# A change to a kernel

A Trainium2 kernel in raw Bass. Each change is traced through the code before it is run; then its result is given, and at the end why.

## The inputs

From the reference program:

~~~python
kernel_name = 'mk_xattn_ffn_d4_seqx_r8_9ecff3'
~~~

The reference program's inputs, by name, type and shape:

~~~text
x: float32 [16, 64, 128]
ctx_1024: float32 [16, 64, 128]
fside_1x16xSxS2_0: float32 [1, 16, 64, 64]
mask_BxS2_if0: int32 [16, 64]
mask_Bx1xSxS2_ik1: int32 [16, 1, 64, 64]
L0_xattn_Wq: float32 [128, 128]
L0_xattn_bq: float32 [128]
L0_xattn_Wk: float32 [128, 128]
L0_xattn_bk: float32 [128]
L0_xattn_Wv: float32 [128, 128]
L0_xattn_bv: float32 [128]
L0_xattn_Wo: float32 [128, 128]
L0_xattn_bo: float32 [128]
L0_ffn_gate_w: float32 [128, 8]
L0_ffn_gate_b: float32 [8]
L0_ffn_rw1: float32 [8, 128, 256]
L0_ffn_rb1: float32 [8, 256]
L0_ffn_rw2: float32 [8, 128, 256]
L0_ffn_rb2: float32 [8, 256]
L0_ffn_rw3: float32 [8, 256, 128]
L0_ffn_rb3: float32 [8, 128]
L0_ffn_sw1: float32 [2, 128, 256]
L0_ffn_sb1: float32 [2, 256]
L0_ffn_sw2: float32 [2, 128, 256]
L0_ffn_sb2: float32 [2, 256]
L0_ffn_sw3: float32 [2, 256, 128]
L0_ffn_sb3: float32 [2, 128]
L1_xattn_wqg: float32 [128]
L1_xattn_bqg: float32 [128]
L1_xattn_wkg: float32 [128]
L1_xattn_bkg: float32 [128]
L1_xattn_wvg: float32 [128]
L1_xattn_bvg: float32 [128]
L1_xattn_wql: float32 [128]
L1_xattn_bql: float32 [128]
L1_xattn_wkl: float32 [128]
L1_xattn_bkl: float32 [128]
L1_xattn_wvl: float32 [128]
L1_xattn_bvl: float32 [128]
L1_xattn_wp: float32 [128]
L1_xattn_bp: float32 [128]
L1_ffn_weight_q: int8 [128, 128]
L1_ffn_weight_scale: float32 [128]
L1_ffn_bias: float32 [128]
L2_xattn_Wk: float32 [128, 128]
L2_xattn_bk: float32 [128]
L2_xattn_Wv: float32 [128, 128]
L2_xattn_bv: float32 [128]
L2_xattn_Wq: float32 [128, 128]
L2_xattn_bq: float32 [128]
L2_xattn_Woff: float32 [80, 128]
L2_xattn_boff: float32 [80]
L2_xattn_Wo: float32 [128, 128]
L2_xattn_bo: float32 [128]
L2_ffn_scores: float32 [512, 8]
L2_ffn_expert_weights: float32 [512, 2]
L2_ffn_expert_indices: int32 [512, 2]
L2_ffn_w1: float32 [8, 128, 512]
L2_ffn_w2: float32 [8, 512, 128]
L2_ffn_bias: float32 [128]
L3_xattn_W_q: float32 [128, 128]
L3_xattn_b_q: float32 [128]
L3_xattn_W_k: float32 [128, 128]
L3_xattn_b_k: float32 [128]
L3_xattn_W_v: float32 [128, 128]
L3_xattn_b_v: float32 [128]
L3_xattn_W_o: float32 [128, 128]
L3_xattn_b_o: float32 [128]
L3_ffn_w_gate: float32 [384, 128]
L3_ffn_w_up: float32 [384, 128]
L3_ffn_w_down: float32 [128, 384]
~~~

## The kernel

This version passes the check below. Parts that the changes do not touch are left out, as marked.

~~~python
from contextlib import ExitStack
import numpy as np
import concourse.bass as bass
from concourse import mybir
P = 128
B, S, D = 16, 64, 128
T = B * S
NT = T // P
H, HD = 16, 8
NK = 5
NE, NSH, TOPK, FH = 8, 2, 2, 256
T2 = 512
# ... lines 13 to 21 left out
ROWS = ["L0_xattn_bv", "L0_xattn_bo", "L1_xattn_wqg", "L1_xattn_wql", "L1_xattn_bqg", "L1_xattn_bql",
# ... lines 23 to 27 left out
NC_EXP = len(COLS)
MATS = ["L0_xattn_Wq", "L0_xattn_Wk", "L0_xattn_Wv", "L0_xattn_Wo",
        "L2_xattn_Wk", "L2_xattn_Wv", "L2_xattn_Wq", "L2_xattn_Wo",
        "L3_xattn_W_q", "L3_xattn_W_k", "L3_xattn_W_v", "L3_xattn_W_o"]
NQ = NE + NSH
C_ID = 0
C_HM = C_ID + P
C_NEGM = C_HM + 4
C_REF = C_NEGM + 1
C_IOTA = C_REF + S
C_ONES = C_IOTA + NE
C_END = C_ONES + 64
# ... lines 40 to 49 left out
    for par in range(2):
        for h2 in range(2):
# ... lines 52 to 63 left out
def over(ap, axis, n):
    wide = ap.unsqueeze(axis)
    shape = list(wide.shape)
    shape[axis] = n
    return wide.broadcast_to(shape)
def build(nc, A, out):
    ctx = ExitStack()
    with ctx:
        def sb(name, shape, dt=F32):
            return ctx.enter_context(nc.sbuf_tensor(name, shape, dt))
        def sem(name):
            return ctx.enter_context(nc.semaphore(name))
        V, G, PE, AC = nc.vector, nc.gpsimd, nc.tensor, nc.scalar
        const = sb("const", [P, C_END])
        rows = sb("rows", [P, len(ROWS), D])
        cols = sb("cols", [P, NC_EXP + 4 * NQ + 2])
        mats = sb("mats", [P, len(MATS), D])
        woff = sb("woff", [P, 2, S])
        x_tm = sb("x_tm", [P, NT, D])
        h_tm = sb("h_tm", [P, NT, D])
        h_fm = sb("h_fm", [P, T])
        ctx_fm = sb("ctx_fm", [P, T])
        ctx_tm = sb("ctx_tm", [P, NT, D])
# ... lines 87 to 91 left out
        arena = sb("arena", [P, 10240])
        weights = sb("weights", [P, 8192])
        ps = ctx.enter_context(nc.psum_tensor("ps", [P, 8, 512], F32))
        def row(name):
            return rows[:, ROWS.index(name), :]
        def col(name):
            i = COLS.index(name)
            return cols[:, i:i + 1]
        def mat(name):
            return mats[:, MATS.index(name), :]
        ident = const[:, C_ID:C_ID + P]
        dve_chain, pool_chain = sem("dve_chain"), sem("pool_chain")
        chained = {"dve": 0, "pool": 0}
        def dve_link(ins):
            chained["dve"] += 1
            ins.then_inc(dve_chain, 1)
            V.wait_ge(dve_chain, chained["dve"])
        def dve_mark(ins):
            chained["dve"] += 1
            ins.then_inc(dve_chain, 1)
            return chained["dve"]
        def pool_link(ins):
# ... lines 114 to 121 stand in the diff
        b3 = sb("b3", [NQ, D])
        gate_w = sb("gate_w", [P, NE])
        gate_b = sb("gate_b", [P, NE])
        w1 = weights[:, 0:NQ * FH].rearrange("p (e h) -> p e h", e=NQ)
        w2 = weights[:, NQ * FH:2 * NQ * FH].rearrange("p (e h) -> p e h", e=NQ)
        w3 = weights[:, 2 * NQ * FH:3 * NQ * FH].rearrange("p (e k d) -> p e k d", e=NQ, k=2)
        block = ctx.enter_context(nc.Block())
        first_mats = 4
# ... lines 130 to 156 stand in the diff
        shift_ready, h_first, h_rest = sem("shift"), sem("h_first"), sem("h_rest")
        shift = sb("shift", [P, NT])
# ... lines 159 to 173 stand in the diff
                    ins = V.bn_aggr(mv[:, j, :], stats[:, j, :])
                dve_link(ins)
                V.tensor_scalar(rstd[:], mv[:, :, 1], EPS, None, ALU.add).then_inc(stat_ready, 1)
                dve.wait_ge(std_ready, n + 1)
# ... lines 178 to 180 left out
                for j in range(ON_DVE):
                    ins = V.tensor_scalar(h_tm[:, j, :], x_tm[:, j, :], mv[:, j, 0:1], rstd[:, j:j + 1],
                                          ALU.subtract, ALU.mult)
                    if j == 3:
                        ins.then_inc(h_first, 1)
# ... lines 186 to 191 stand in the diff
                for j in range(ON_DVE, NT):
# ... lines 193 to 198 stand in the diff
                        AC.activation(h_fm[:, 512 * k:512 * k + 512], ps[:, 4 + k, :], ACT.Copy)\
                            .then_inc(hf_ready, 1)
            if feature_major:
                @block.tensor
                def _(pe):
                    if n == 0:
                        pe.wait_ge(const_in, 16)
# ... lines 206 to 218 left out
        def wait_h_tm(eng):
            eng.wait_ge(h_first, n_sub[0])
            eng.wait_ge(h_rest, 2 * n_sub[0])
        def wait_h_fm(eng, half=1):
            eng.wait_ge(hf_ready, 2 * n_fm[0] - 1 + half)
        k_fm = sb("k_fm", [P, T])
        q_fm = sb("q_fm", [P, T])
        o_fm = sb("o_fm", [P, T])
        SCALE = 1.0 / float(np.sqrt(np.float32(HD)))
        kx = kexp[:].rearrange("p (b h k) -> p b h k", b=B, h=4)
        vx = v4[:].rearrange("p (b c m) -> p b c m", b=B, c=8)
        l2buf = sb("l2buf", [P, 8192])
        bqs = sb("bqs", [P, 2])
        bias = arena[:, 8192:9216]
        masks = arena[:, 9216:9728].bitcast(I32).rearrange("p (j k) -> p j k", j=NT)
# ... lines 234 to 240 stand in the diff
            v_ps, v_sb, vx_ready, bq_ok = s("v_ps"), s("v_sb"), s("vx"), s("bq")
            vdup = work[:, 0:2048].rearrange("p (i b e) -> p i b e", i=4, b=4)
            nb = len(banks)
            def guard(t, width, scratch):
# ... lines 245 to 254 left out
            def expand_keys(dve):
                dve.wait_ge(k_sb, 2)
                for k in range(2):
                    src = over(k_fm[:, 512 * k:512 * k + 512].rearrange("p (b k) -> p b k", b=8), 2, 4)
                    hm = over(over(const[:, C_HM:C_HM + 4], 2, S), 1, 8)
                    ins = V.tensor_tensor(kx[:, 8 * k:8 * k + 8], src, hm, ALU.mult)
                ins.then_inc(kx_ready, 1)
            def evacuate(dve, g):
                dve.wait_ge(rows_in, 16)
                dve.wait_ge(v_ps, g + 1)
                V.tensor_tensor(vdup[:, g], ps[:, banks[g % nb], :].rearrange("p (b e) -> p b e", b=4),
                                over(row(bv), 1, 4), ALU.add).then_inc(v_sb, 1)
            def guard_values(dve, half):
                dve.wait_ge(v_sb, 4)
                guard(vdup[:, 2 * half:2 * half + 2].rearrange("p i b e -> p (i b e)"), 1024, work[:, 2048:5120])
                if half == 1:
                    V.sem_inc(v_sb, 1)
            def guard_keys(dve):
                dve.wait_ge(k_sb, 2)
                guard(k_fm[:], T, work[:, 2048:5120])
            def spread_values(act, parts=range(4)):
                act.wait_ge(v_sb, 5 if masked else 4)
                act.wait_ge(cleared, V4_CLEAR_AGAIN if masked else V4_CLEAR)
                for part in parts:
                    h2, par = part // 2, part % 2
                    r = slice(64 * h2, 64 * h2 + 64)
                    c0 = (par * 2 + h2) * HD
                    for g in range(4):
                        src = vdup[r, g].rearrange("p b (c h d) -> p b c h d", c=4, h=4)[:, :, :, par * 2 + h2, :]
                        dst = vx[r, 4 * g:4 * g + 4].rearrange("p b (c t) m -> p b c t m", t=2)[:, :, :, par, c0:c0 + HD]
                        ins = AC.activation(dst, src, ACT.Copy)
                    ins.then_inc(vx_ready, 1)
            @block.tensor
            def _(pe):
                ready(pe)
                if layer == "L0":
                    pe.wait_ge(ctxf_in, 16)
                    pe.wait_ge(mats0_in, 16)
                else:
                    pe.wait_ge(mats_in, 32)
                for k in range(0 if keys else 2):
                    PE.matmul(ps[:, 6 + k, :], mat(wk), ctx_fm[:, 512 * k:512 * k + 512],
                              start=True, stop=True).then_inc(k_ps, 1)
                if not keys:
                    pe.wait_ge(k_sb, 2)
                for g in range(4):
                    if g >= nb:
                        pe.wait_ge(v_sb, g - nb + 1)
                    for b in range(4):
                        for h2 in range(2):
                            ins = PE.matmul(ps[64 * h2:64 * h2 + 64, banks[g % nb], 128 * b:128 * b + 128],
                                            ctx_fm[:, (4 * g + b) * S:(4 * g + b + 1) * S], mat(wv),
                                            start=True, stop=True)
                    ins.then_inc(v_ps, 1)
            @block.scalar
            def _(act):
                ready(act)
                act.wait_ge(cols_in, 16)
                for k in range(0 if keys else 2):
# ... lines 314 to 323 stand in the diff
                dve.wait_ge(const_in, 16)
# ... lines 325 to 385 stand in the diff
                        if g >= 2:
                            pe.wait_ge(sc_ready, 4 * t + g - 1)
                        for b in range(2):
                            ins = PE.matmul(ps[64 * b:64 * b + 64, 2 * (t % 2) + g % 2, 256 * (g // 2):256 * (g // 2) + 256],
                                            q_fm[32 * g:32 * g + 32, t * P + 64 * b:t * P + 64 * b + 64],
                                            kx[32 * g:32 * g + 32, 2 * t + b].rearrange("p h k -> p (h k)"),
                                            start=True, stop=True)
# ... lines 393 to 398 stand in the diff
                        for c in range(4):
                            ins = PE.transpose(ps[:, 4 + k, 128 * c:128 * c + 128],
                                               prob[j % 3][:, (4 * k + c) * 128:(4 * k + c + 1) * 128], ident)
                        ins.then_inc(ptT_ready, 1)
                def weigh_values(j):
                    pe.wait_ge(pt_ready, 2 * j + 2)
                    if j == 0:
                        pe.wait_ge(vx_ready, 4)
# ... lines 407 to 419 left out
                for t in range(NT + 3):
# ... lines 421 to 428 left out
                    if 0 <= t - 3 < NT:
                        j = t - 3
                        pe.wait_ge(of_ready, j + 1)
                        if j >= 1:
                            pe.wait_ge(y_added, j)
# ... lines 434 to 436 left out
            def _(act):
                for t in range(NT + 2):
                    if t < NT:
                        act.wait_ge(sub_ready, t + 1)
                        AC.activation(prob[t % 3], prob[t % 3], ACT.Exp).then_inc(exp_ready, 1)
# ... lines 442 to 449 left out
            if masked:
                @block.gpsimd
                def _(pool):
                    wait_h_tm(pool)
                    pool.wait_ge(rows_in, 16)
                    pool_link(G.tensor_tensor(x_tm[:], x_tm[:], over(row(bo), 1, NT), ALU.add))
                    for j in range(NT):
                        pool.wait_ge(mx_ready, j + 1)
                        pr3 = prob[j % 3].rearrange("p (h k) -> p h k", h=H)
                        G.tensor_tensor(pr3, pr3, over(mx[:, j % 2], 2, S), ALU.subtract).then_inc(sub_ready, 1)
            @block.vector
            def _(dve):
                if masked:
                    dve.wait_ge(bm_ready, NT)
                for t in range(NT + 5):
                    if t < NT:
                        pr = prob[t % 3].rearrange("p (g h k) -> p g h k", g=4, h=4)
# ... lines 467 to 498 left out
                    if 0 <= t - 3 < NT:
                        j = t - 3
                        dve.wait_ge(o_ready, j + 1)
                        if masked:
                            dve_link(V.tensor_scalar(rb, ps[:, 6, 128:256], 1.0, None, ALU.max))
                            V.reciprocal(rb, rb).then_inc(rb_ready, 1)
                        else:
                            V.reciprocal(rb, ps[:, 6, 128:256]).then_inc(rb_ready, 1)
                        dve.wait_ge(rb_ready, j + 1)
# ... lines 508 to 513 stand in the diff
                        dve.wait_ge(y_added, t - 4)
# ... lines 515 to 522 stand in the diff
            lg_ps, gates_ok, gT_ps, gT_ok = s("logits"), s("gates"), s("gatesT"), s("gatesT_sb")
            shifted, powered = s("less_max"), s("exp")
            by_ps = s("bias_ps")
            up_ps, silu_ok, glu_ok, y_ps, y_added = s("up_ps"), s("silu"), s("glu"), s("y_ps"), s("y_added")
            lin_ps = s("lin_ps")
            lg = arena[:, 0:64].rearrange("p (j e) -> p j e", j=NT)
            pr = arena[:, 64:128].rearrange("p (j e) -> p j e", j=NT)
            t1 = arena[:, 128:192].rearrange("p (j e) -> p j e", j=NT)
            t2 = arena[:, 192:256].rearrange("p (j e) -> p j e", j=NT)
            first = arena[:, 256:320].rearrange("p (j e) -> p j e", j=NT)
            m8 = arena[:, 320:328]
            back = arena[:, 328:336]
            gates = arena[:, 336:336 + NT * NQ].rearrange("p (j e) -> p j e", j=NT)
# ... lines 536 to 578 stand in the diff
                dve_link(V.tensor_tensor(first, first, pr, ALU.mult))
                V.tensor_tensor(gates[:, :, 0:NE], lg, first, ALU.add).then_inc(gates_ok, 1)
            @block.tensor
# ... lines 582 to 587 stand in the diff
                            pe.wait_ge(silu_ok, 2 * (u - 1) + k + 1)
                        PE.matmul(ps[:, k, :], w1[:, e, P * k:P * k + P], h_fm[:, t], start=True, stop=True)\
                            .then_inc(up_ps, 1)
                    for k in range(2):
                        if u >= 1:
                            pe.wait_ge(glu_ok, 2 * (u - 1) + k + 1)
                        PE.matmul(ps[:, 2 + k, :], w2[:, e, P * k:P * k + P], h_fm[:, t], start=True, stop=True)\
                            .then_inc(lin_ps, 1)
                def down(u):
                    e, half = units[u]
                    pe.wait_ge(glu_ok, 2 * u + 2)
                    if u >= 2:
                        pe.wait_ge(y_added, u - 1)
                    for t in range(4):
                        for k in range(2):
# ... lines 603 to 614 stand in the diff
                                ins = PE.transpose(ps[0:NQ, 6 + k, P * j:P * j + P], gates[:, 4 * k + j, :], ident)
                            ins.then_inc(gT_ps, 1)
                        pe.wait_ge(gT_ok, 2)
                        for k in range(2):
                            for j in range(4):
                                ins = PE.matmul(ps[:, 6 + k, P * j:P * j + P],
# ... lines 621 to 624 left out
            def _(act):
                for u, (e, half) in enumerate(units):
                    for k in range(2):
                        act.wait_ge(up_ps, 2 * u + k + 1)
                        if u >= 1:
# ... lines 630 to 643 stand in the diff
                    for t in range(4):
                        j = 4 * half + t
                        ins = V.scalar_tensor_tensor(out=x_tm[:, j], in0=ps[:, 4 + u % 2, P * t:P * t + P],
                                                     scalar=gates[:, j, e:e + 1], in1=x_tm[:, j],
                                                     op0=ALU.mult, op1=ALU.add)
                    ins.then_inc(y_added, 1)
                for u, (e, half) in enumerate(units):
                    for k in range(2):
                        dve.wait_ge(lin_ps, 2 * u + k + 1)
                        dve.wait_ge(silu_ok, 2 * u + k + 1)
                        if u >= 2:
# ... lines 655 to 668 stand in the diff
                all_stats(range(4))
                accumulate(len(units) - 1)
                dve.wait_ge(y_added, len(units))
                all_stats(range(4, NT))
                V.sem_inc(x_done, 1)
        wn = sb("wn", [P, 9, P])
        wT = sb("wT", [P, 9, P])
        halves_done = sem("halves_done")
        ffn3_in, scales_ok, wq_ok, wT_ps, wT_ok = (sem("ffn3_in"), sem("scales"), sem("ffn3_w"), sem("ffn3_wT_ps"),
                                                    sem("ffn3_wT"))
# ... lines 679 to 681 left out
        def _(sp):
            for i, name in enumerate(("w_gate", "w_up")):
                sp.dma_start(wn[:, 3 * i:3 * i + 3, :], A[name].rearrange("(c p) i -> p c i", p=P)).then_inc(ffn3_in, 16)
            sp.dma_start(wn[:, 6:9, :], A["w_down"].rearrange("p (c i) -> p c i", c=3)).then_inc(ffn3_in, 16)
# ... lines 686 to 695 left out
        def _(pool):
            pool.wait_ge(scales_ok, 1)
            pool_link(G.tensor_tensor(blocks, blocks, over(winv[:], 2, 32), ALU.mult))
            pool_link(G.tensor_scalar(blocks, blocks, MAGIC, -MAGIC, ALU.add, ALU.add))
            G.tensor_tensor(blocks, blocks, over(wsc[:], 2, 32), ALU.mult).then_inc(wq_ok, 1)
# ... lines 701 to 703 left out
        mask_in, picks_in, picks_ok = sem("mask_in"), sem("picks_in"), sem("picks_ok")
        kv_ps, kv_ok = sem("def_kv_ps"), sem("def_kv")
        kv = kexp[:].rearrange("p (j h v b d) -> p j h v b d", j=NT, h=H, v=2, b=2)
        @block.sync
        def _(sp):
            sp.dma_start(l2buf[:, 0:26 * P], A["picks"]).then_inc(picks_in, 16)
            for b in range(2):
                sp.dma_start(mask_sb[S * b:S * b + S],
                             A["mask"].rearrange("(j b) s -> b j s", b=2)[b].partition_broadcast(S)).then_inc(mask_in, 16)
# ... lines 713 to 715 left out
        kg_ok, vg_ok = sem("chan_k"), sem("chan_v")
        @block.gpsimd
        def _(pool):
            pool.wait_ge(picks_in, 16)
            G.tensor_copy(picks_b[:].rearrange("p a b -> p (a b)"), l2buf[:, 0:26 * P]).then_inc(picks_ok, 1)
            pool.wait_ge(x_done, 1)
            G.memset(kexp[:], 0.0).then_inc(cleared, 1)
            pool.wait_ge(picks_ok, 1)
            G.memset(l2buf[:, 0:4096], 0.0).then_inc(cleared, 1)
            pool.wait_ge(ctxt_in, 16)
            pool.wait_ge(rows_in, 16)
# ... lines 727 to 733 left out
        def _(act):
            act.wait_ge(cols_in, 16)
            act.wait_ge(ctxf_in, 16)
            for i, name in enumerate(("g", "l")):
                AC.activation(va[:, i], ctx_fm[:], ACT.Identity, bias=col(f"L1_xattn_bv{name}"),
                              scale=col(f"L1_xattn_wv{name}")).then_inc(vg_ok, 1)
# ... lines 740 to 756 left out
        def keys_values_l2_blocks(act, banks):
            act.wait_ge(cleared, KV_CLEAR)
            for bank in banks:
                act.wait_ge(kv_ps, bank + 1)
                for b in range(2):
                    r = slice(S * b, S * b + S)
                    for v in range(2):
                        src = ps[r, 6 + bank % 2, :].rearrange("p (j v h d) -> p j v h d", j=2, v=2, h=H)[:, :, v]
                        ins = AC.activation(kv[r, 2 * bank:2 * bank + 2, :, v, b, :], src, ACT.Copy)
                    ins.then_inc(kv_ok, 1)
        def channel_attention(n):
            s = lambda name: sem(f"chan_{name}")
            q_ok, s_ps, sub_ok, e_ok, ab_ok, y_ps = (
# ... lines 770 to 778 left out
            def _(dve):
                wait_h_tm(dve)
                for i, name in enumerate(("g", "l")):
                    dve_link(V.tensor_tensor(qa[:, i], h_tm[:], over(row(f"L1_xattn_wq{name}"), 1, NT), ALU.mult))
                    V.tensor_tensor(qa[:, i], qa[:, i], over(row(f"L1_xattn_bq{name}"), 1, NT), ALU.add)\
                        .then_inc(q_ok, 1)
                dve_link(V.tensor_tensor(x_tm[:], x_tm[:], over(row("L1_xattn_bp"), 1, NT), ALU.add))
            @block.tensor
            def _(pe):
# ... lines 788 to 795 left out
                for i in range(sets):
                    pe.wait_ge(kg_ok, 2 * i + 2)
                    pe.wait_ge(q_ok, i + 1)
# ... lines 799 to 848 left out
            def _(act):
                for k, (bank, c0, c1) in enumerate(weight_banks):
                    act.wait_ge(wT_ps, k + 1)
                    AC.activation(wT[:, c0:c1, :].rearrange("p c k -> p (c k)"), ps[:, bank, 0:P * (c1 - c0)], ACT.Copy)\
                        .then_inc(wT_ok, 1)
                for i in range(sets):
                    act.wait_ge(sub_ok, i + 1)
                    AC.activation(at[:, B * i:B * i + B], at[:, B * i:B * i + B], ACT.Exp,
                                  scale=float(D) ** -0.5).then_inc(e_ok, 1)
                keys_values_l2_blocks(act, (0, 1))
# ... lines 859 to 875 left out
            def _(sp):
                sp.dma_start(wq8[:], A["wq8"]).then_inc(wq8_in, 16)
# ... lines 878 to 919 left out
            def _(act):
                keys_values_l2_blocks(act, (2, 3))
                act.wait_ge(xT_ps, 1)
                AC.activation(xT, ps[:, 0, :].bitcast(BF16), ACT.Copy).then_inc(xT_ok, 1)
        int8_linear(3)
        def deformable(n):
            s = lambda name: sem(f"def_{name}")
            q_ps, q_sb, qt_ps, qt_ok, qx_ok = s("q_ps"), s("q_sb"), s("qt_ps"), s("qt"), s("qx")
# ... lines 928 to 946 left out
            t1 = [l2buf[:, 6144:6656], spare[:, 512:1024]]
# ... lines 948 to 951 left out
            units = [(hg, half) for hg in range(4) for half in range(2)]
# ... lines 953 to 989 left out
            def _(act):
                for k in range(2):
                    act.wait_ge(q_ps, k + 1)
                    AC.activation(q_fm[:, 512 * k:512 * k + 512], ps[:, 6 + k, :], ACT.Identity,
                                  bias=col("L2_xattn_bq")).then_inc(q_sb, 1)
                for g in range(2):
                    act.wait_ge(off_ps, g + 1)
                    AC.activation(off[g], ps[:, 2 + g, :], ACT.Identity,
                                  bias=cols[:, NC_EXP + 4 * NQ + g:NC_EXP + 4 * NQ + g + 1]).then_inc(off_sb, 1)
                    if g == 0:
                        for k in range(2):
                            act.wait_ge(l3_keys[0], k + 1)
                            AC.activation(k_fm[:, 512 * k:512 * k + 512], ps[:, k, :], ACT.Identity,
                                          bias=col("L3_xattn_b_k")).then_inc(l3_keys[1], 1)
# ... lines 1004 to 1027 left out
            def _(pool):
                positions(pool, G, pool_link, 0, slice(4, 8), parts1_ok)
                positions(pool, G, pool_link, 1, slice(0, 8), parts1_ok)
            @block.vector
            def _(dve):
                positions(dve, V, dve_link, 0, slice(0, 4), parts_ok)
                dve.wait_ge(qt_ps, 1)
                for c in range(4):
                    src = ps[:, c // 2, 256 * (c % 2):256 * (c % 2) + 256].rearrange("p (b h d) -> p h b d", b=2, h=H)
                    bias = over(row("L2_xattn_bq").rearrange("p (h d) -> p h d", h=H), 2, 2)
                    ins = V.tensor_tensor(qt[:, c], src, bias, ALU.add)
                ins.then_inc(qt_ok, 1)
                wait_h_tm(dve)
                dve_link(V.tensor_tensor(x_tm[:], x_tm[:], over(row("L2_xattn_bo"), 1, NT), ALU.add))
# ... lines 1042 to 1252 left out
        def _(pe):
            pe.wait_ge(picks_ok, 1)
        deformable(4)
        moe2_in = sem("moe2_in")
        bias_in, bm_ready, bm_done = sem("bias_in"), sem("bias_seen"), sem("bias_ready")
# ... lines 1258 to 1328 left out
            def _(act):
                for e in range(NE):
                    if e >= 2:
                        act.wait_ge(y_ps, e - 1)
                    for k in range(4):
                        act.wait_ge(up_ps, 4 * e + k + 1)
                        AC.activation(hid[:, e % 2, k, :], ps[:, k, :], ACT.Gelu).then_inc(g_ok, 1)
                    beside_gelu(act, e)
        @block.sync
        def _(sp):
            sp.wait_ge(x_done, 2)
            sp.dma_start(m2w1, A["moe2_w1"]).then_inc(moe2_in, 16)
            sp.dma_start(m2w2, A["moe2_w2"]).then_inc(moe2_in, 16)
            sp.dma_start(idx[:], A["moe2_idx"]).then_inc(moe2_in, 16)
            sp.dma_start(gw[:], A["moe2_gw"]).then_inc(moe2_in, 16)
        @block.gpsimd
        def _(pool):
            pool.wait_ge(x_done, 5)
            G.memset(v4[:], 0.0).then_inc(cleared, 1)
        @block.sync
        def _(sp):
            sp.wait_ge(x_done, 5)
            sp.dma_start(masks, A["attn_mask"].rearrange("(j p) k -> p j k", p=P)).then_inc(bias_in, 16)
            for b in range(2):
                sp.dma_start(bias[S * b:S * b + S].rearrange("p (h k) -> p h k", h=H),
                             A["attn_bias"].rearrange("h q k -> q h k")).then_inc(bias_in, 16)
        def free_after_5(eng):
            eng.wait_ge(x_done, 5)
        l3, (evacuate, guard_keys, expand_keys, guard_values, spread_values, l3_v_sb) = keys_values(
            6, "L3", "L3_xattn_W_k", "L3_xattn_W_v", "L3_xattn_b_q", "L3_xattn_b_k", "L3_xattn_b_v",
            True, l2buf[:, 0:5120], (6, 7, 3, 2), free_after_5, keys=l3_keys)
# ... lines 1360 to 1387 left out
        def _(pool):
            pen = arena[:, 7680:8192].rearrange("p (j k) -> p j k", j=NT)
            for i, j in enumerate(seen_order):
                pool.wait_ge(bm_ready, i + 1)
                G.tensor_tensor(seen_bias[:, j], seen_bias[:, j], over(pen[:, j], 1, H), ALU.add)\
                    .then_inc(bm_done, 1)
# ... lines 1394 to 1460 left out
                def evacuate(i):
                    for m in range(6 * i, 6 * i + 6):
                        act.wait_ge(mm_ps, m + 1)
                        AC.activation((gate, up)[i][:, 512 * (m % 6):512 * (m % 6) + 512], ps[:, m % 4, :], ACT.Copy)\
                            .then_inc(mm_sb, 1)
# ... lines 1466 to 1560 left out
        def _(sp):
            for k in range(2):
                sp.wait_ge(halves_done, k + 1)
                sp.dma_start(out.rearrange("(j p) d -> p j d", p=P)[:, 4 * k:4 * k + 4], x_tm[:, 4 * k:4 * k + 4])\
                    .then_inc(out_done, 16)
            sp.wait_ge(out_done, 32)
# ... lines 1567 to 1583 left out
    cols = np.concatenate(
        [np.stack([a[n] for n in COLS], 1)]
        + [biases[i].reshape(NQ, 2, P).transpose(2, 0, 1).reshape(P, 2 * NQ) for i in (1, 2)]
        + [boff.reshape(P, 2)], 1)
# ... lines 1588 to 1609 left out
    arrays, A = {}, {}
# ... lines 1611 to 1613 left out
        A[name] = nc.dram_tensor(f"in_{name}", v.shape, mybir.dt.from_np(v.dtype), kind="ExternalInput").ap()
# ... lines 1615 to 1618 left out
~~~

## The check

Each version is built for the chip and then run in the instruction-level simulator with its race detector on. The run must end, and the outputs must be finite and agree with the reference within bounds. A version can fail by a data race, a semaphore race, a deadlock, NaN or inf, wrong values, a read of memory that it has not written, or a refusal by the build. The simulator fills memory that was never written with NaN and refuses most reads of bytes that still belong to an earlier tile.

## Change 1, to the kernel above

~~~diff
--- before.py
+++ after.py
@@ -114,8 +114,9 @@
             chained["pool"] += 1
             ins.then_inc(pool_chain, 1)
             G.wait_ge(pool_chain, chained["pool"])
-        x_in, const_in, ctxf_in, ctxt_in = sem("x_in"), sem("const_in"), sem("ctxf_in"), sem("ctxt_in")
+        x_in, const_in, ctxf_in, ctxt_in = [sem("x_in0"), sem("x_in1")], sem("const_in"), sem("ctxf_in"), sem("ctxt_in")
         rows_in, cols_in, mats_in = sem("rows_in"), sem("cols_in"), sem("mats_in")
+        rows0_in = sem("rows0_in")
         moe0_in = sem("moe0_in")
         x_done = sem("x_done")
         hf_ready = sem("hf_ready")
@@ -130,27 +131,34 @@
         mats0_in = sem("mats0_in")
         @block.sync
         def _(sp):
-            sp.dma_start(mats[:, 0:first_mats], A["mats"][:, 0:first_mats]).then_inc(mats0_in, 16)
-            sp.dma_start(x_tm[:], A["x"].rearrange("(j p) d -> p j d", p=P)).then_inc(x_in, 16)
+            x_rows = A["x"].rearrange("(j p) d -> p j d", p=P)
+            for k in range(2):
+                sp.dma_start(x_tm[:, 4 * k:4 * k + 4], x_rows[:, 4 * k:4 * k + 4]).then_inc(x_in[k], 16)
             sp.dma_start(const[:], A["const"]).then_inc(const_in, 16)
+            sp.dma_start(cols[:], A["cols"]).then_inc(cols_in, 16)
+            sp.dma_start(rows[:, 0:2], A["rows"][0:2].partition_broadcast(P)).then_inc(rows0_in, 16)
+            sp.wait_ge(ctxf_in, 16)
+            sp.wait_ge(const_in, 16)
             sp.dma_start(w1, A["moe0_w1"]).then_inc(moe0_in, 16)
             sp.dma_start(w2, A["moe0_w2"]).then_inc(moe0_in, 16)
             sp.dma_start(w3, A["moe0_w3"]).then_inc(moe0_in, 16)
             sp.dma_start(b3[:], A["moe0_b3"]).then_inc(moe0_in, 16)
             sp.dma_start(gate_w[:], A["gate_w"]).then_inc(moe0_in, 16)
             sp.dma_start(gate_b[:], A["gate_b"].partition_broadcast(P)).then_inc(moe0_in, 16)
+            sp.dma_start(rows[:, 2:], A["rows"][2:].partition_broadcast(P)).then_inc(rows_in, 16)
+            sp.dma_start(ctx_tm[:], A["ctx"].rearrange("(j p) d -> p j d", p=P)).then_inc(ctxt_in, 16)
             sp.dma_start(mats[:, first_mats:], A["mats"][:, first_mats:]).then_inc(mats_in, 16)
             sp.dma_start(woff[:], A["woff"]).then_inc(mats_in, 16)
         @block.scalar
         def _(act):
+            act.dma_start(mats[:, 0:first_mats], A["mats"][:, 0:first_mats]).then_inc(mats0_in, 16)
             act.dma_start(ctx_fm[:], A["ctx_fm"]).then_inc(ctxf_in, 16)
-            act.dma_start(cols[:], A["cols"]).then_inc(cols_in, 16)
-            act.dma_start(rows[:], A["rows"].partition_broadcast(P)).then_inc(rows_in, 16)
-            act.dma_start(ctx_tm[:], A["ctx"].rearrange("(j p) d -> p j d", p=P)).then_inc(ctxt_in, 16)
         cleared = sem("cleared")
         V4_CLEAR, KV_CLEAR, AB_CLEAR, V4_CLEAR_AGAIN = 1, 2, 3, 4
+        table, table_set = sb("table", [P, 2]), sem("table_set")
         @block.gpsimd
         def _(pool):
+            G.memset(table[:], 1.0).then_inc(table_set, 1)
             G.memset(v4[:], 0.0).then_inc(cleared, 1)
         n_sub, n_fm = [0], [0]
         stat_ready, std_ready, tr_ready = sem("var"), sem("std"), sem("hT")
@@ -159,15 +167,16 @@
         ON_DVE = 5
         def tile_stats(j):
             return V.bn_stats(stats[:, j, :], x_tm[:, j, :])
-        def layernorm(feature_major=True):
+        def layernorm(feature_major=True, between=None):
             n = n_sub[0]
             n_sub[0] += 1
             nf = n_fm[0]
             @block.vector
             def _(dve):
                 if n == 0:
-                    dve.wait_ge(x_in, 16)
                     for j in range(NT):
+                        if j % 4 == 0:
+                            dve.wait_ge(x_in[j // 4], 16)
                         ins = tile_stats(j)
                     dve_link(ins)
                 for j in range(NT):
@@ -186,6 +195,9 @@
                 ins.then_inc(h_rest, 1)
             @block.scalar
             def _(act):
+                if n == 0:
+                    act.wait_ge(table_set, 1)
+                AC.activation(table[:, 1:2], table[:, 0:1], ACT.Sqrt)
                 act.wait_ge(stat_ready, n + 1)
                 AC.activation(rstd[:], rstd[:], ACT.Sqrt).then_inc(std_ready, 1)
                 act.wait_ge(shift_ready, n + 1)
@@ -193,6 +205,8 @@
                     ins = AC.activation(h_tm[:, j, :], x_tm[:, j, :], ACT.Identity, bias=shift[:, j:j + 1],
                                         scale=rstd[:, j:j + 1])
                 ins.then_inc(h_rest, 1)
+                if between is not None:
+                    between(act)
                 if feature_major:
                     for k in range(2):
                         act.wait_ge(tr_ready, 2 * nf + k + 1)
@@ -234,7 +248,7 @@
         seen = arena[:, 9728:10240].rearrange("p (j k) -> p j k", j=NT)
         seen_scale = arena[:, 7168:7680].rearrange("p (j k) -> p j k", j=NT)
         seen_bias = l2buf[:].rearrange("p (j h k) -> p j h k", j=NT, h=H)
-        def keys_values(n, layer, wk, wv, bq, bk, bv, masked, work, banks, ready, before_dve=None, keys=None):
+        def keys_values(n, layer, wk, wv, bq, bk, bv, masked, work, banks, ready, keys=None):
             s = lambda name: sem(f"{layer}_{name}")
             k_ps, k_sb = keys or (s("k_ps"), s("k_sb"))
             kx_ready = s("kx")
@@ -314,10 +328,6 @@
                     act.wait_ge(k_ps, k + 1)
                     AC.activation(k_fm[:, 512 * k:512 * k + 512], ps[:, 6 + k, :], ACT.Identity,
                                   bias=col(bk)).then_inc(k_sb, 1)
-            if before_dve is not None:
-                before_dve()
-            if not masked:
-                block.scalar(spread_values)
             @block.vector
             def _(dve):
                 ready(dve)
@@ -325,61 +335,64 @@
                 dve.wait_ge(cols_in, 16)
                 V.tensor_scalar(bqs[:, int(masked):int(masked) + 1], col(bq), 1.0 if masked else SCALE, None,
                                 ALU.mult).then_inc(bq_ok, 1)
-                if not masked:
-                    expand_keys(dve)
-                    for g in range(4):
-                        evacuate(dve, g)
+            return (kx_ready, vx_ready, bq_ok, guard), (evacuate, guard_keys, expand_keys, guard_values, spread_values, v_sb)
+        def attention(n, layer, wq, wo, bo, prepared, masked, bm_ready=None):
             if masked:
-                return (kx_ready, vx_ready, bq_ok, guard), (evacuate, guard_keys, expand_keys, guard_values, spread_values, v_sb)
-            return kx_ready, vx_ready, bq_ok, guard
-        def attention(n, layer, wq, wo, bo, prepared, masked, bm_ready=None):
-            kx_ready, vx_ready, bq_ok, guard = prepared
+                kx_ready, vx_ready, bq_ok, guard = prepared
+            else:
+                kx_ready, vx_ready, bq_ok, v_sb = prepared
             s = lambda name: sem(f"{layer}_{name}")
+            bo_added = s("bo_added")
             prob = [arena[:, 1024 * i:1024 * i + 1024] for i in range(3)]
             pT = [arena[:, 3072 + 1024 * i:4096 + 1024 * i] for i in range(2)]
             mx = arena[:, 6144:6144 + 32].rearrange("p (i h) -> p i h", i=2)
             rb = arena[:, 6208:6208 + 128]
             ones = const[:, C_ONES:C_ONES + 64].rearrange("p (t m) -> p t m", t=2)
-            q_ps, q_sb = s("q_ps"), s("q_sb")
+            q_ps, q_sb = (s("q_ps"), s("q_sb")) if masked else (l0_q_ps, l0_q_sb)
             q_ok, mx_ready, clean = (s("q_ok"), s("max"), s("clean")) if masked else (None, None, None)
             sc_ready, sc_read, sub_ready, exp_ready = s("scores"), s("scores_read"), s("less_max"), s("exp")
             ptT_ready, pt_ready = s("probsT"), s("probsT_sb")
             o_ready, rb_ready = s("o_ps"), s("sums")
             of_ready, y_ready, y_added = s("o_fm"), s("y"), s("y_added")
-            @block.tensor
-            def _(pe):
-                if layer == "L3":
+            if masked:
+                @block.tensor
+                def _(pe):
                     pe.wait_ge(x_done, n)
-                for k in range(2):
-                    wait_h_fm(pe, k if masked else 1)
-                    PE.matmul(ps[:, 6 + k, :], mat(wq), h_fm[:, 512 * k:512 * k + 512],
-                              start=True, stop=True).then_inc(q_ps, 1)
-            @block.scalar
-            def _(act):
-                act.wait_ge(bq_ok, 1)
-                for k in range(2):
-                    act.wait_ge(q_ps, k + 1)
-                    AC.activation(q_fm[:, 512 * k:512 * k + 512], ps[:, 6 + k, :], ACT.Identity,
-                                  bias=bqs[:, int(masked):int(masked) + 1], scale=1.0 if masked else SCALE)\
-                        .then_inc(q_sb, 1)
-            @block.vector
-            def _(dve):
-                if masked:
+                    for k in range(2):
+                        wait_h_fm(pe, k)
+                        PE.matmul(ps[:, 6 + k, :], mat(wq), h_fm[:, 512 * k:512 * k + 512],
+                                  start=True, stop=True).then_inc(q_ps, 1)
+                @block.scalar
+                def _(act):
+                    act.wait_ge(bq_ok, 1)
+                    for k in range(2):
+                        act.wait_ge(q_ps, k + 1)
+                        AC.activation(q_fm[:, 512 * k:512 * k + 512], ps[:, 6 + k, :], ACT.Identity,
+                                      bias=bqs[:, 1:2]).then_inc(q_sb, 1)
+                @block.vector
+                def _(dve):
                     for k in range(2):
                         dve.wait_ge(q_sb, k + 1)
                         guard(q_fm[:, 512 * k:512 * k + 512], 512, arena[:, 0:3072])
                         V.sem_inc(q_ok, 1)
-                else:
-                    wait_h_tm(dve)
-                    dve.wait_ge(rows_in, 16)
-                    dve_link(V.tensor_tensor(x_tm[:], x_tm[:], over(row(bo), 1, NT), ALU.add))
+            else:
+                @block.gpsimd
+                def _(pool):
+                    wait_h_tm(pool)
+                    pool.wait_ge(rows0_in, 16)
+                    pool.wait_ge(v_sb, 4)
+                    G.tensor_tensor(x_tm[:], x_tm[:], over(row(bo), 1, NT), ALU.add).then_inc(bo_added, 1)
             @block.tensor
             def _(pe):
-                pe.wait_ge(q_ok if masked else q_sb, 1 if masked else 2)
+                pe.wait_ge(q_ok if masked else q_sb, 1)
                 pe.wait_ge(kx_ready, 1)
                 def scores(t):
-                    if masked and t == NT // 2:
-                        pe.wait_ge(q_ok, 2)
+                    if t == NT // 2:
+                        pe.wait_ge(q_ok if masked else q_sb, 2)
+                    if t == NT // 2 and not masked:
+                        pe.wait_ge(kx_ready, 2)
+                    if t == 1 and not masked:
+                        pe.wait_ge(v_sb, 2)
                     for g in range(4):
                         if t >= 2 and g < 2:
                             pe.wait_ge(sc_read, 2 * (t - 2) + g + 1)
@@ -393,6 +406,8 @@
                         ins.then_inc(sc_ready, 1)
                 def transposes(j):
                     pe.wait_ge(clean if masked else exp_ready, j + 1)
+                    if j == 0 and not masked:
+                        pe.wait_ge(v_sb, 4)
                     for k in range(2):
                         if j >= 1:
                             pe.wait_ge(pt_ready, 2 * (j - 1) + k + 1)
@@ -508,6 +523,8 @@
                         V.tensor_tensor(o_fm[:, j * P:j * P + P], ps[:, 6, 0:128], rb, ALU.mult).then_inc(of_ready, 1)
                     if 0 <= t - 4 < NT:
                         j = t - 4
+                        if j == 0 and not masked:
+                            dve.wait_ge(bo_added, 1)
                         dve.wait_ge(y_ready, j + 1)
                         V.tensor_tensor(x_tm[:, j], x_tm[:, j], ps[:, 7, 0:128], ALU.add).then_inc(y_added, 1)
                     if 0 <= t - 5 < NT:
@@ -515,8 +532,81 @@
                         ins = tile_stats(t - 5)
                 dve_link(ins)
                 V.sem_inc(x_done, 1)
-        l0 = keys_values(0, "L0", "L0_xattn_Wk", "L0_xattn_Wv", "L0_xattn_bq", "L0_xattn_bk", "L0_xattn_bv",
-                         False, arena[:, 0:5120], (0, 1, 2, 3), lambda eng: None, layernorm)
+        def first_keys_values():
+            s = lambda name: sem(f"L0_{name}")
+            k_ps, k_sb, kx_ready = s("k_ps"), s("k_sb"), s("kx")
+            v_ps, v_sb, vx_ready, bq_ok = s("v_ps"), s("v_sb"), s("vx"), s("bq")
+            vdup = arena[:, 0:2048].rearrange("p (i b e) -> p i b e", i=4, b=4)
+            v_banks = (2, 3, 4, 5)
+            @block.tensor
+            def _(pe):
+                pe.wait_ge(mats0_in, 16)
+                pe.wait_ge(ctxf_in, 16)
+                for k in range(2):
+                    PE.matmul(ps[:, 6 + k, :], mat("L0_xattn_Wk"), ctx_fm[:, 512 * k:512 * k + 512],
+                              start=True, stop=True).then_inc(k_ps, 1)
+            def keep_keys(act):
+                for k in range(2):
+                    act.wait_ge(k_ps, k + 1)
+                    AC.activation(k_fm[:, 512 * k:512 * k + 512], ps[:, 6 + k, :], ACT.Identity,
+                                  bias=col("L0_xattn_bk")).then_inc(k_sb, 1)
+            layernorm(between=keep_keys)
+            @block.tensor
+            def _(pe):
+                def values(g):
+                    for b in range(4):
+                        for h2 in range(2):
+                            ins = PE.matmul(ps[64 * h2:64 * h2 + 64, v_banks[g], 128 * b:128 * b + 128],
+                                            ctx_fm[:, (4 * g + b) * S:(4 * g + b + 1) * S], mat("L0_xattn_Wv"),
+                                            start=True, stop=True)
+                    ins.then_inc(v_ps, 1)
+                values(0)
+                values(1)
+                pe.wait_ge(k_sb, 2)
+                for k in range(2):
+                    wait_h_fm(pe, k)
+                    PE.matmul(ps[:, 6 + k, :], mat("L0_xattn_Wq"), h_fm[:, 512 * k:512 * k + 512],
+                              start=True, stop=True).then_inc(l0_q_ps, 1)
+                values(2)
+                values(3)
+            @block.scalar
+            def _(act):
+                act.wait_ge(bq_ok, 1)
+                for k in range(2):
+                    act.wait_ge(l0_q_ps, k + 1)
+                    AC.activation(q_fm[:, 512 * k:512 * k + 512], ps[:, 6 + k, :], ACT.Identity,
+                                  bias=bqs[:, 0:1], scale=SCALE).then_inc(l0_q_sb, 1)
+                AC.activation(table[:, 1:2], table[:, 0:1], ACT.Exp)
+                act.wait_ge(cleared, V4_CLEAR)
+                for part in range(4):
+                    h2, par = part // 2, part % 2
+                    r = slice(64 * h2, 64 * h2 + 64)
+                    c0 = (par * 2 + h2) * HD
+                    for g in range(4):
+                        act.wait_ge(v_sb, g + 1)
+                        src = vdup[r, g].rearrange("p b (c h d) -> p b c h d", c=4, h=4)[:, :, :, par * 2 + h2, :]
+                        dst = vx[r, 4 * g:4 * g + 4].rearrange("p b (c t) m -> p b c t m", t=2)[:, :, :, par, c0:c0 + HD]
+                        ins = AC.activation(dst, src, ACT.Copy)
+                    ins.then_inc(vx_ready, 1)
+            @block.vector
+            def _(dve):
+                dve.wait_ge(const_in, 16)
+                dve.wait_ge(cols_in, 16)
+                V.tensor_scalar(bqs[:, 0:1], col("L0_xattn_bq"), SCALE, None, ALU.mult).then_inc(bq_ok, 1)
+                for k in range(2):
+                    dve.wait_ge(k_sb, k + 1)
+                    src = k_fm[:, 512 * k:512 * k + 512].rearrange("p (b k) -> p b k", b=8)
+                    for h in range(4):
+                        ins = V.tensor_scalar(kx[:, 8 * k:8 * k + 8, h], src, const[:, C_HM + h:C_HM + h + 1], None, ALU.mult)
+                    ins.then_inc(kx_ready, 1)
+                dve.wait_ge(rows0_in, 16)
+                for g in range(4):
+                    dve.wait_ge(v_ps, g + 1)
+                    V.tensor_tensor(vdup[:, g], ps[:, v_banks[g], :].rearrange("p (b e) -> p b e", b=4),
+                                    over(row("L0_xattn_bv"), 1, 4), ALU.add).then_inc(v_sb, 1)
+            return kx_ready, vx_ready, bq_ok, v_sb
+        l0_q_ps, l0_q_sb = sem("L0_q_ps"), sem("L0_q_sb")
+        l0 = first_keys_values()
         attention(0, "L0", "L0_xattn_Wq", "L0_xattn_Wo", "L0_xattn_bo", l0, False)
         def moe0(n):
             s = lambda name: sem(f"moe0_{name}")
@@ -536,43 +626,30 @@
             gT = arena[0:NQ, 512:512 + T]
             silu = arena[:, 2048:2048 + 1024].rearrange("p (k t) -> p k t", k=2)
             glu = arena[:, 4096:4096 + 2048].rearrange("p (i k t) -> p i k t", i=2, k=2)
-            units = [(e, half) for e in range(NQ) for half in range(2)]
+            units = [(e, half) for e in (*range(NE, NQ), *range(NE)) for half in range(2)]
+            SHARED = 2 * NSH
             def bias_col(which, e, k):
                 i = NC_EXP + which * 2 * NQ + 2 * e + k
                 return cols[:, i:i + 1]
-            @block.tensor
-            def _(pe):
-                pe.wait_ge(moe0_in, 96)
-                wait_h_fm(pe)
-                for j in range(NT):
-                    ins = PE.matmul(ps[:, 6, NE * j:NE * j + NE], h_fm[:, j * P:j * P + P], gate_w[:],
-                                    start=True, stop=True)
-                ins.then_inc(lg_ps, 1)
-            @block.scalar
-            def _(act):
-                act.wait_ge(shifted, 1)
-                AC.activation(pr, t1, ACT.Exp).then_inc(powered, 1)
             def pick_first(src, dst):
                 dve_link(V.tensor_reduce(m8, src, AX.X, ALU.max))
                 dve_link(V.tensor_tensor(t2, src, over(m8, 2, NE), ALU.is_equal))
                 dve_link(V.tensor_tensor(t2, t2, over(back, 1, NT), ALU.mult))
                 dve_link(V.tensor_reduce(m8, t2, AX.X, ALU.max))
                 dve_link(V.tensor_tensor(dst, t2, over(m8, 2, NE), ALU.is_equal))
-            @block.vector
-            def _(dve):
-                V.tensor_scalar(back, const[:, C_IOTA:C_IOTA + NE], -1.0, float(NE), ALU.mult, ALU.add)
-                V.memset(gates, 1.0 / NSH)
-                dve.wait_ge(moe0_in, 96)
+            def logits(dve):
                 dve.wait_ge(lg_ps, 1)
                 dve_link(V.tensor_tensor(lg, ps[:, 6, 0:64].rearrange("p (j e) -> p j e", j=NT),
                                          over(gate_b[:], 1, NT), ALU.add))
                 dve_link(V.tensor_reduce(m8, lg, AX.X, ALU.max))
                 V.tensor_tensor(t1, lg, over(m8, 2, NE), ALU.subtract).then_inc(shifted, 1)
+            def probabilities(dve):
                 dve.wait_ge(powered, 1)
                 dve_link(V.tensor_reduce(m8, pr, AX.X, ALU.add))
                 dve_link(V.reciprocal(m8, m8))
                 dve_link(V.tensor_tensor(pr, pr, over(m8, 2, NE), ALU.mult))
                 pick_first(pr, first)
+            def second(dve):
                 dve_link(V.scalar_tensor_tensor(out=t1, in0=first, scalar=-2.0, in1=pr, op0=ALU.mult, op1=ALU.add))
                 dve_link(V.tensor_tensor(lg, first, pr, ALU.mult))
                 pick_first(t1, first)
@@ -582,6 +659,8 @@
             def _(pe):
                 def up(u):
                     e, half = units[u]
+                    if u < 2:
+                        wait_h_fm(pe, u)
                     t = slice(512 * half, 512 * half + 512)
                     for k in range(2):
                         if u >= 1:
@@ -603,12 +682,17 @@
                             ins = PE.matmul(ps[:, 4 + u % 2, P * t:P * t + P], glu[:, u % 2, k, P * t:P * t + P],
                                             w3[:, e, k, :], start=(k == 0), stop=(k == 1))
                     ins.then_inc(y_ps, 1)
+                pe.wait_ge(moe0_in, 96)
                 up(0)
                 up(1)
+                for j in range(NT):
+                    ins = PE.matmul(ps[:, 6, NE * j:NE * j + NE], h_fm[:, j * P:j * P + P], gate_w[:],
+                                    start=True, stop=True)
+                ins.then_inc(lg_ps, 1)
                 for u in range(len(units)):
                     if u >= 1 and u + 1 < len(units):
                         up(u + 1)
-                    if u == 1:
+                    if u == SHARED:
                         pe.wait_ge(gates_ok, 1)
                         for k in range(2):
                             for j in range(4):
@@ -630,14 +714,21 @@
                             act.wait_ge(glu_ok, 2 * (u - 1) + k + 1)
                         AC.activation(silu[:, k, :], ps[:, k, :], ACT.Silu, bias=bias_col(0, e, k)).then_inc(silu_ok, 1)
                     if u == 1:
+                        act.wait_ge(shifted, 1)
+                        AC.activation(pr, t1, ACT.Exp).then_inc(powered, 1)
+                    if u == SHARED + 1:
                         for k in range(2):
                             act.wait_ge(gT_ps, k + 1)
                             AC.activation(gT[:, 512 * k:512 * k + 512], ps[0:NQ, 6 + k, :], ACT.Copy).then_inc(gT_ok, 1)
             @block.vector
             def _(dve):
-                dve.wait_ge(gates_ok, 1)
+                V.tensor_scalar(back, const[:, C_IOTA:C_IOTA + NE], -1.0, float(NE), ALU.mult, ALU.add)
+                dve_link(V.memset(gates, 1.0 / NSH))
+                dve.wait_ge(moe0_in, 96)
                 def accumulate(u):
                     e, half = units[u]
+                    if u == SHARED:
+                        dve.wait_ge(gates_ok, 1)
                     dve.wait_ge(y_ps, u + 1)
                     if u >= 2:
                         dve.wait_ge(y_added, u - 1)
@@ -655,14 +746,20 @@
                             dve.wait_ge(y_ps, u - 1)
                         V.scalar_tensor_tensor(out=glu[:, u % 2, k, :], in0=ps[:, 2 + k, :], scalar=bias_col(1, e, k),
                                                in1=silu[:, k, :], op0=ALU.add, op1=ALU.mult).then_inc(glu_ok, 1)
+                    if u == 1:
+                        logits(dve)
                     if u == 2:
+                        probabilities(dve)
+                    if u == 3:
+                        second(dve)
+                    if u == SHARED + 1:
                         for k in range(2):
                             dve.wait_ge(by_ps, k + 1)
                             dve_link(V.tensor_tensor(x_tm[:, 4 * k:4 * k + 4], x_tm[:, 4 * k:4 * k + 4],
                                                      ps[:, 6 + k, :].rearrange("p (j d) -> p j d", j=4), ALU.add))
                     if u >= 2:
                         accumulate(u - 2)
-                    if u == 4:
+                    if u == 8:
                         input_scales(dve)
                 accumulate(len(units) - 2)
                 dve.wait_ge(y_added, len(units) - 1)
~~~

### Trace

1. The hunks, in order.
- `x_in` becomes two semaphores, and `rows0_in` is new.
- Loads: x goes in two halves on SP, then const, cols, rows 0:2, a wait, and the moe0 loads, remaining rows, ctx_tm and mats. ACT loads first mats and ctx_fm.
- A new SBUF `table` [P,2] is set by Pool, with `table_set`.
- `layernorm` gains a dummy Sqrt and a `between` hook.
- `keys_values` loses its unmasked branches.
- `attention` unmasked: Pool adds bo (`bo_added`), and PE gains waits on `kx_ready`, `q_sb` and `v_sb`.
- `first_keys_values` is new: banks 6,7 for K and Q, banks 2..5 for V, `vdup` in arena 0:2048.
- `moe0`: shared experts run first, and the gate work is interleaved into the unit loops.

2. Loads. `x_in[j // 4]` is waited at j=0 and j=4, one DMA of 16 each. `moe0_in` gets six DMAs, 96, matching `wait_ge(moe0_in, 96)`. `rows[:, 0:2]` covers `L0_xattn_bv` and `L0_xattn_bo`, the first two names of `ROWS`, and `rows0_in` guards both readers: DVE before the V evacuation and Pool before the bo add. `mats_in` still gets 32. SP's waits on `ctxf_in` and `const_in` are met by DMAs already issued or issued by ACT without a wait. No cycle arises there.

3. `table`: Pool's memset increments `table_set`; ACT waits for it at n=0 before reading column 0. Only ACT writes column 1 in the printed lines. Operands are SBUF [P,1], legal for ACT.

4. Does every new reader of `cols` wait for the load? The load is `sp.dma_start(cols[:], A["cols"]).then_inc(cols_in, 16)`. The new ACT reader is `keep_keys`: `act.wait_ge(k_ps, k + 1)`, then an activation with `bias=col("L0_xattn_bk")`. The old path, now unused by L0, had `act.wait_ge(cols_in, 16)` directly before this activation.
- ACT's earlier printed waits are `table_set`, `stat_ready`, `shift_ready` and `k_ps`. `k_ps` stands for `mats0_in` and `ctxf_in`; `stat_ready` for `x_in[0]` and `x_in[1]`; `table_set` for a Pool memset. None stands for `cols_in`.
- DVE does wait for `cols_in`, but in the block after `layernorm(between=keep_keys)`, and its `bq_ok` is waited by ACT only after `keep_keys`.
- PE waits `const_in` for the h transposes, a different DMA. Being issued near cols on SP gives nothing: the Trainium skill's DMA Bandwidth & Descriptors page says completion is not FIFO per issuing engine and only the full semaphore count shows the data landed.
- So the first trip, k=0, reads the `bk` column of `cols` unordered with the DMA that writes it. The layernorm lines left out (178 to 180 among them) are unseen, but they belong to a function common to all layers and no printed line supplies the wait. In time the small load probably lands before ACT finishes its normalisation, so the values may well be right; the access is still a race.

5. PSUM in the prologue. K in banks 6,7 is evacuated by `k_sb` 2 before PE's Q matmuls there. The h transposes use banks 4,5 (`ps[:, 4 + k, :]`); `values(2)` and `values(3)` write 4 and 5 after `wait_h_fm(pe, 1)`, so ACT's copies are done. Banks 2,3 are free for `values(0)` and `values(1)`.
Scores t=0 take banks 0,1, t=1 takes 2,3 after `v_sb` 2. Transposes at j=0 write 4,5 after `v_sb` 4. Bank 6 is rewritten by the value product after `vx_ready` 4, which ACT reaches after both Q evacuations in its FIFO. The banks hold.

6. Scores and keys. kx is produced per half: `kx_ready` 1 covers batches 0..7, and t=0..3 use `2*t+b`, 0..7. At t=4, `kx_ready` 2 and `q_sb` 2 are waited. Indices agree.

7. Is `vdup` still being read when attention writes `prob`? `vdup` is `arena[:, 0:2048]`, four groups of 512 columns. `prob[0]` is arena 0:1024, groups 0 and 1; `prob[1]` is 1024:2048, groups 2 and 3.
- ACT now evacuates Q first (`l0_q_sb`), and only then runs 16 copies from `vdup`: part 0 reads g=0..3, part 1 reads them again, up to part 3.
- PE's scores(0) waits `q_sb` 1 and `kx_ready` 1, neither implying any spread copy. DVE, after its fourth V evacuation, enters the attention loop at t=0 with `pr = prob[t % 3]`, the buffer which it hands to ACT's Exp through `sub_ready`.
- Previously `block.scalar(spread_values)` preceded the Q evacuation on ACT, so `q_sb` implied the reads were over. Now, before the first fill of `prob`, only `vx_ready` tells that, and its one printed waiter is PE in `weigh_values`. The DVE body at 467 to 498 is left out, so the exact write is unseen; on the printed lines, nothing orders DVE's fill of arena 0:1024 after ACT's parts 1..3. This one could also corrupt values.

8. Pool's bo add: `wait_h_tm` covers all readers of x_tm in normalisation; DVE's first residual add waits `bo_added`. That pair is ordered.

9. moe0. u=0 is (8,0), and SHARED=4. PE at u=4 issues up(5), then waits `gates_ok`, given by DVE in `second` at u=3. ACT's gT copies sit at u=5 after Silu(5), which needs glu(4) and up(5), both ahead; PE's `gT_ok` wait is therefore met. No deadlock. `up(0)` waits half 0 and `up(1)` half 1. Accumulating the shared units reads gate columns 8,9, set to 0.5 by the linked memset.

10. The bias add moved to u=5. DVE then reads x_tm[:, 0:4], written by accumulate(2) at u=4, which raised `y_added` to 3. glu(5) waits `y_ps` 4, whose down(3) waited `y_added` 2 only. The old place, u=2, preceded every accumulate. The skill's VectorE page says program order there does not make a read-after-write safe, and that one intervening op removed the measured staleness. Glu(5) supplies two, so the values are likely right, but no semaphore orders the pair; a weaker race.

11. Weighing. No deadlock or illegal operand was found. The earliest fault is step 4: ACT reads `cols` in `keep_keys` with no path from `cols_in`, on every schedule. Step 7 follows, then step 10. The forecast is a data race reported in the L0 prologue, on `cols` against its DMA, with the `vdup`/`prob` overlap behind it. A refused read of a column not yet written is the less likely first sign.

Verdict before the run: it fails with a data race (chance of passing: 4 in 100).

### Result

The version failed with a data race.

~~~text
RaceCondition: Single-core race (core 0)
READ(cols) without proper synchronization with prior op WRITE(cols) that updates cols_in to 16, but this READ only waited on cols_in >= 0. The prior op is SDMA packets on HWDGE queue of SP (qSPDynamicHW) engines 0,1,2,3,4,5,6,7,8,9,10,11,12,13,14,15 (#3 on engine 0).
Prior Instruction I-55 :  SP DMACopy out=[dt.float32@cols_set:[[51, 128], [1, 51]]] in=[dt.float32@in_cols_set:[[51, 128], [1, 51]]] queue=qSPDynamicHW mode=Copy oob_is_err=True cce_op=AluOpType.bypass single_packet=False ant_dge_precooked=True  update:S[cols_in]+=16
Current Instruction I-126 : ACT Activation wait:S[L0_k_ps]>=1 out=[dt.float32@k_fm_set:[[1024, 128], [1, 512]]] in=[dt.float32@ps_set+3072:[[4096, 128], [1, 512]], dt.float32@cols_set+1:[[51, 128], [1, 1]], 1, 0] func=ActivationFunctionType.Identity  update:S[L0_k_sb]++1
~~~

## Trying a fix

Step 4: I-126 is the `bk` activation in `keep_keys`, `L0_k_ps` >= 1; I-55 loads `cols`, and ACT never waited for `cols_in` 16. DVE has also lost its `rows_in` wait ahead of the row reads in `channel_attention`. Steps 7 and 10 are mended too.

~~~diff
--- before.py
+++ after.py
@@ -477,4 +477,6 @@
                 if masked:
                     dve.wait_ge(bm_ready, NT)
+                else:
+                    dve.wait_ge(vx_ready, 4)
                 for t in range(NT + 5):
                     if t < NT:
@@ -547,4 +549,5 @@
                               start=True, stop=True).then_inc(k_ps, 1)
             def keep_keys(act):
+                act.wait_ge(cols_in, 16)
                 for k in range(2):
                     act.wait_ge(k_ps, k + 1)
@@ -754,4 +757,5 @@
                         second(dve)
                     if u == SHARED + 1:
+                        dve.wait_ge(y_added, SHARED - 1)
                         for k in range(2):
                             dve.wait_ge(by_ps, k + 1)
@@ -876,4 +880,5 @@
             def _(dve):
                 wait_h_tm(dve)
+                dve.wait_ge(rows_in, 16)
                 for i, name in enumerate(("g", "l")):
                     dve_link(V.tensor_tensor(qa[:, i], h_tm[:], over(row(f"L1_xattn_wq{name}"), 1, NT), ALU.mult))
~~~

ACT now waits for all of `cols` before its first bias read. `vx_ready` 4 puts every `vdup` read before DVE fills `prob`; `y_added` 3 is raised by accumulate(2), already issued; `rows_in` 16 covers the L1 rows. None of these waits closes a cycle, since each producer runs without the waiter's later work. The main risk is another inherited wait lost in lines left out. Chance of passing: 80 in 100.

The patched version passed the check.

The pass confirms that the first fault is gone; the patched version was not run on a chip. The `cols_in` wait cures it and keeps the change. `vx_ready` 4 before DVE's whole loop gives up DVE's overlap of early softmax work with ACT's copies; another place for `vdup` would keep it. No run tested the `vx_ready`, `y_added` or `rows_in` hunk alone. Whether the `rows_in` wait was needed rests on left-out lines.

## Why change 1 failed

The rule is that a reader of a load issued from SP or ACT, as here, needs the load's full count, on its own engine or through a semaphore that implies it; the Trainium skill's DMA page states that only the full 16 shows that all data landed. Before change 1, `act.wait_ge(cols_in, 16)` in `keys_values` protected this activation. A chip can be harmed too: a late load would give a wrong key bias. How often it would be late is not run.

The trace in hindsight. The forecast before the run was right, and step 4 decided it. Step 3 has one false sentence, "Only ACT writes column 1 in the printed lines": Pool's `G.memset(table[:], 1.0)` writes both columns, and `table_set` orders that write before ACT's.

Step 7's overlap of `vdup` with `prob[0]` and `prob[1]` rested partly on left-out DVE lines, and the failing run stopped before it could show. The patched version orders it by `vx_ready` at 4. Step 10's unordered bias add was likewise not shown by a run; the patched version waits for `SHARED - 1`, which is 3 and matches that step's count.

To carry over. When a helper is rewritten for one layer and a load moves to another queue, list each wait of the old path and check that every new reader of that buffer still has one on its own engine, or through a semaphore that implies it. An earlier issue of the DMA does not show that its data landed.
